# A change to a kernel

A Trainium2 kernel in raw Bass. Each change is traced through the code before it is run; then its result is given, and at the end why.

## The inputs

From the reference program:

~~~python
kernel_name = 'mk_vit_tower_d2_tok_img768_r4_1c9512'
~~~

The reference program's inputs, by name, type and shape:

~~~text
x: float32 [16, 3, 96, 96]
L0_tok_W_proj: float32 [192, 768]
L0_tok_b_proj: float32 [192]
L0_attn_gamma: float32 [192]
L0_attn_beta: float32 [192]
L0_attn_w_qkv: float32 [192, 2304]
L0_attn_w_out: float32 [768, 192]
L0_attn_b_out: float32 [192]
L0_ffn_w_in: float32 [1024, 192]
L0_ffn_g_in: float32 [192]
L0_ffn_w_out: float32 [192, 512]
L0_ffn_g_out: float32 [512]
L1_attn_qkv_weight: float32 [576, 192]
L1_attn_q_bias: float32 [192]
L1_attn_v_bias: float32 [192]
L1_attn_proj_weight: float32 [192, 192]
L1_attn_proj_bias: float32 [192]
L1_attn_ttt_lr_weight: float32 [12, 1, 192]
L1_attn_ttt_lr_bias: float32 [12, 1]
L1_attn_ttt_norm_weight: float32 [12, 16]
L1_attn_ttt_norm_bias: float32 [12, 16]
L1_attn_W1: float32 [12, 16, 16]
L1_attn_b1: float32 [12, 1, 16]
L1_ffn_gate_w: float32 [8, 192]
L1_ffn_w13: float32 [8, 1024, 192]
L1_ffn_w2: float32 [8, 192, 512]
L1_ffn_norm_w: float32 [8, 192]
~~~

## The kernel

This version passes the check below. Parts that the changes do not touch are left out, as marked.

~~~python
import math
from contextlib import ExitStack
import numpy as np
import concourse.bass as bass
from concourse import mybir
F32, F16, U32 = mybir.dt.float32, mybir.dt.float16, mybir.dt.uint32
ALU, ACT, AX = mybir.AluOpType, mybir.ActivationFunctionType, mybir.AxisListType
B, NP, D = 16, 36, 192
T = B * NP
CPP = 768
KC = CPP // 128
NT = -(-T // 128)
HF = D // 2
AH, AD = 12, 64
HP = AH // 2
PAIRS = B // 2
FH = 512
TH, TD = 12, 16
G3 = 3
TT = -(-B // G3)
TR = G3 * NP
E, CAP = 8, int(math.ceil(1.25 * 2 * T / 8))
# ... lines 23 to 26 left out
QCOLS = ((0, T // 2 + 64 - NP), (T // 2 + 64 - NP, T))
PARTS = ((0, 0), (0, 1), (1, 0))
MAGIC = 12582912.0
TABLES = ("tri", "iota", "iota8", "slot", "rowbase", "spare", "early", "tid", "bmask", "hsel", "bd")
# ... lines 31 to 37 left out
def rows_of(i):
    return min(128, T - 128 * i)
def tower(nc, d, out):
    ctx = ExitStack()
    with ctx:
        def sb(name, shape, dt=F32):
            return ctx.enter_context(nc.sbuf_tensor(name, shape, dt))
        def sem(name):
            return ctx.enter_context(nc.semaphore(name))
# ... lines 47 to 96 left out
        sg = carve(at, 4, FH)
# ... lines 98 to 151 left out
        xc = sb("xc", [128, NT, D])
# ... lines 153 to 155 left out
        def row(name, r=128):
            o, n = ROWS[name]
            return rows[0:r, o:o + n]
# ... lines 159 to 168 left out
        bmask = sb("bmask", [TR, G3])
        hsel = sb("hsel", [HF, 2, TH])
        bd = sb("bd", [HF + 1, HF])
        stage_a, stage2 = sb("stage_a", [128, 4 * FH]), sb("stage2", [128, 4, D])
        stage13 = stage_a[0:HF, :].rearrange("p (j n) -> p j n", j=2)
        woraw = arenaK[:, K_W:K_W + HP * D].rearrange("p (k n) -> p k n", k=HP)
        wiq, w2q = sb("wiq", [HF, 2, 2 * FH], F16), sb("w2q", [128, 4, D], F16)
        wa = sb("wa", [HF, 2, 2 * D])
        wb = sb("wb", [HF, 2, 2 * D + TH])
        wkn = sb("wkn", [HF, 2, D])
        w1s = sb("w1s", [HF, 2, TD])
        bdw1 = sb("bdw1", [HF + 1, 2, HF])
        wpj = sb("wpj", [HF, 2, D])
        gateT = sb("gateT", [HF, 2, E])
        st, mv = sb("st", [128, NT, 6]), sb("mv", [128, NT, 2])
        arg, rs, half_ = sb("arg", [128, 2 * NT]), sb("rs", [128, 2 * NT]), sb("mhalf", [128, 2 * NT])
        mx, sm, ri = sb("mx", [128, 2, AH]), sb("sm", [128, 2, AH]), sb("ri", [128, 2, AH])
        am, c1, qs = sb("am", [128, NT]), sb("c1", [128, NT]), sb("qs", [128, NT])
        am2, c2, ssq = sb("am2", [128, NT]), sb("c2", [128, NT]), sb("ssq", [128, NT])
        wsum, mw, sw, mwd = sb("wsum", [128, 2]), sb("mw", [128, 2]), sb("sw", [128, 2]), sb("mwd", [128, 2])
        tail = 4 * (EW13 + EW2)
        hv = [arenaV[0:TR, tail + TT * TH * n:tail + TT * TH * (n + 1)] for n in range(6)]
        sig = arenaV[0:TR, tail + TT * TH * 6:tail + TT * TH * 7].rearrange("p (t h) -> p t h", t=TT)
        rowb = rows[0:TR, 0:2 * D + TH]
        gam2, b1c = row("b_out", TR), row("b1", TR)
        wmean = sb("wmean", [HF, 2])
# ... lines 195 to 201 stand in the diff
        dve_s, act_s, pool_s = sem("dve_step"), sem("act_step"), sem("pool_step")
        ln_arg, ln_pow, ln_x = sem("ln_arg"), sem("ln_pow"), sem("ln_x")
        ld = {}
        def loaded(name):
            name = "tables" if name in TABLES else name
            if name not in ld:
                ld[name] = sem(f"loaded_{name}")
            return ld[name]
# ... lines 210 to 217 stand in the diff
        negated = sem("expert_hi_negated")
        x_hi, x_lo, wv_hi, wv_lo, wqk_hi, wqk_lo, wo_hi, wo_lo = (sem(n) for n in (
            "patch_hi", "patch_lo", "wv_hi", "wv_lo", "wqk_hi", "wqk_lo", "wo_hi", "wo_lo"))
        xn_hi, xn_lo, q_hi, k_hi, v_hi, p_hi, p_lo, ao_hi = (sem(n) for n in (
            "xn_hi", "xn_lo", "q_hi", "k_hi", "v_hi", "p_hi", "p_lo", "ao_hi"))
        tt_sq, tt_var, tt_sqrt, tt_sig, tt_g = (sem(n) for n in (
            "ttt_square", "ttt_var", "ttt_sqrt", "ttt_sigmoid", "ttt_grad"))
        tw_hi, tw_lo, x1_hi = (sem(n) for n in ("ttt_weight_hi", "ttt_weight_lo", "ttt_x_hi"))
        z_squared, e_done, o_done = (sem(n) for n in ("ttt_z_squared", "ttt_rstd_spread", "ttt_out"))
        mk_done, lam, ex1, cw_done, xs_f, xs_hi, xs_done = (sem(n) for n in (
            "mask_done", "logit_gap", "gap_exp", "cw_done", "xs_scaled", "xs_hi", "xs_lo"))
        oh_done, oht_done, z_hi, act_hi, act_lo, yp_done = (sem(n) for n in (
            "onehot", "onehotT", "z_hi", "act_hi", "act_lo", "y_split"))
        cleared, placed, x_stored, picked, tok_done, get_done = (sem(n) for n in (
            "scratch_cleared", "zero_made", "x_rows_stored", "choices_onehot", "tokens_marked", "get_index"))
        gathered = [sem(f"rows_of_choice{x}_gathered") for x in range(2)]
        zr_loaded = [sem(f"rows_of_expert{e}_loaded") for e in range(E)]
        y_stored = [sem(f"y_of_expert{e}_stored") for e in range(E)]
        fin, stored = sem("output_ready"), sem("output_stored")
        use, count = {}, [0] * 8
        ring = [0, list(range(8))]
        def plan(*key, at=None):
            if at is None:
                at = ring[1][ring[0] % len(ring[1])]
                ring[0] += 1
            use[key] = (at, count[at])
            count[at] += 1
# ... lines 245 to 256 left out
        for s in range(PAIRS + 4):
            if 0 <= s - 4:
                plan("PV", s - 4)
            if 0 <= s - 3 < PAIRS:
                plan("PT", s - 3, 0)
                plan("PT", s - 3, 1)
            if s < 3:
                for hp in (2 * s, 2 * s + 1):
                    plan("k", hp, 1)
# ... lines 266 to 273 stand in the diff
        idle_from = count[IDLE]
        ring = [0, [b for b in range(8) if b != IDLE]]
        FFN_ORDER = [("xiT", 0), ("xiT", 1), ("xiT", 2), ("gate", 0), ("gate", 1), ("xiT", 3), ("xiT", 4)] + [
# ... lines 277 to 351 left out
        class Steps:
            def __init__(self, eng, s):
                self.eng, self.s, self.n = eng, s, 0
            def do(self, ins):
                ins.then_inc(self.s, 1)
                self.n += 1
            def settle(self):
                if self.n:
                    self.eng.wait_ge(self.s, self.n)
            def then(self, ins):
                self.do(ins)
                self.settle()
        def expert_high(pool, e):
            if e == 0:
                wait_full(pool, "PV", PAIRS - 1)
            if e == E - 1:
                wait_full(pool, "proj", NT - 1)
            nc.gpsimd.dma_start(w13p[e][:, 0], d["w13"][:, e]).then_inc(expert_loaded[e], 16)
            nc.gpsimd.dma_start(w2p[e][:, 0], d["w2"][:, e]).then_inc(expert_loaded[e], 16)
        def negate_high(act, e):
            act.wait_ge(expert_loaded[e], 32)
            nc.scalar.activation(w13p[e][:, 1], w13p[e][:, 0], ACT.Copy, scale=-1.0).then_inc(negated, 1)
            nc.scalar.activation(w2p[e][:, 1], w2p[e][:, 0], ACT.Copy, scale=-1.0).then_inc(negated, 1)
        def expert_low(pool, e):
            pool.wait_ge(negated, 2 * e + 2)
            nc.gpsimd.dma_start(w13p[e][:, 1], d["w13"][:, e], accum_op=ALU.add).then_inc(expert_loaded[e], 16)
            nc.gpsimd.dma_start(w2p[e][:, 1], d["w2"][:, e], accum_op=ALU.add).then_inc(expert_loaded[e], 16)
        block = ctx.enter_context(nc.Block())
        @block.sync
        def _(sp):
            def load(dst, name, src=None):
                sp.dma_start(dst, d[name] if src is None else src).then_inc(loaded(name), 16)
            for k in range(KC):
                sp.dma_start(xraw[:, k, :], d["xT"][:, k, :]).then_inc(loaded(f"x{k}"), 16)
                sp.dma_start(wpraw[:, k, :], d["wpT"][:, k, :]).then_inc(loaded(f"x{k}"), 16)
# ... lines 387 to 433 left out
        def _(pe):
# ... lines 435 to 446 left out
            pe.wait_ge(loaded("idh"), 16)
            def x_transposed(key, ln, tiles=range(NT)):
                pe.wait_ge(loaded("idf"), 16)
# ... lines 450 to 485 left out
            def output_projection(i):
                pe.wait_ge(wo_lo, 1)
                r = rows_of(i)
                wait_evac(pe, "PV", min(PAIRS - 1, (128 * (i + 1) - 1) // 72))
                bk = claim(pe, "wo", i)
                for hp in range(HP):
                    for n, (a_, w_) in enumerate(PARTS):
                        ins = mm(bk[0:r, 0:D], aoT[:, a_, hp, 128 * i:128 * i + r], woT[:, w_, hp, :],
                                 start=hp + n == 0, stop=hp == HP - 1 and n == 2)
                fills(ins, "wo", i)
# ... lines 496 to 520 left out
            for s in range(PAIRS + 4):
# ... lines 522 to 524 left out
                if 0 <= p < PAIRS:
# ... lines 526 to 530 left out
                        fills(ins, "PT", p, c)
                if s < 3:
                    for hp in (2 * s, 2 * s + 1):
# ... lines 534 to 541 stand in the diff
                for _ in range(n):
                    mm(bank[IDLE][:, :], idh[:, :], tri[:, 0:1].broadcast_to([128, 512]), start=True, stop=True)
            pe.wait_ge(free[IDLE], idle_from)
            pe.wait_ge(loaded("tri"), 16)
            keep_awake(20)
            def xi_transposed(i):
                r = rows_of(i)
                bk = claim(pe, "xiT", i)
                pe.wait_ge(q_ready, i + 1)
# ... lines 551 to 554 left out
            def gate_up(i):
                r = rows_of(i)
                pe.wait_ge(wq_done, 2)
                wait_evac(pe, "xiT", i)
                for key, o in (("gate", FH), ("up", 0)):
                    bk = claim(pe, key, i)
                    for j in range(2):
                        ins = mm(bk[0:r, :], xiT[:, j, 128 * i:128 * i + r], wiq[:, j, o:o + FH], start=j == 0, stop=j == 1)
                    fills(ins, key, i)
            for key, i in FFN_ORDER:
                (xi_transposed if key == "xiT" else gate_up)(i)
# ... lines 566 to 572 stand in the diff
                    ins = mm(bk[0:HF, D * c + HF * j:D * c + HF * j + HF], wkn[:, j, HF * c:HF * c + HF], bdw1[0:HF, j, :],
                             start=True, stop=True)
            fills(ins, "wz")
            for i in range(NT):
# ... lines 577 to 580 left out
                pe.wait_ge(yi_done, i + 1)
# ... lines 582 to 599 left out
            def ttt_linear(grp):
                for key, w, o, n in (("B", wb16, 0, 2 * D + TH), ("A", wa16, D, D)):
# ... lines 602 to 618 left out
            pe.wait_ge(loaded("tables"), 16 * len(TABLES))
            pe.wait_ge(zeroed, 4)
            def weight_gradient(t):
                pe.wait_ge(tt_g, t // 3 + 1)
                wait_evac(pe, "A", t)
                for j in range(2):
                    bk = claim(pe, "gW", t, j)
                    for b in range(G3):
                        ins = mm(bk[0:HF + 1, HF * b:HF * b + HF], Km[:, G3 * t + b, j, :], GG[:, t, HF * j:HF * j + HF],
                                 start=True, stop=True)
# ... lines 629 to 635 stand in the diff
                for j in range(2):
                    wait_evac(pe, "gW", u, j)
                bk = claim(pe, "Z", u)
                for j in range(2):
                    mm(bk[0:HF, TR * j:TR * j + TR], bdw1[:, j, :], q32[:, j, TR * u:TR * u + TR], start=True, stop=False)
# ... lines 641 to 646 left out
            for n in range(2):
# ... lines 648 to 655 left out
                for t in range(3):
                    pe.wait_ge(z_squared, 3 * n + t + 1)
                    for j in range(2):
                        ins = mm(bk[0:TR, TH * t:TH * t + TH], sqf[:, t, j, :], hsel[:, j, :], start=j == 0, stop=j == 1)
# ... lines 660 to 669 left out
            pe.wait_ge(loaded("wpj"), 16)
# ... lines 671 to 686 left out
            pe.wait_ge(loaded("gateT"), 16)
# ... lines 688 to 697 left out
            pe.wait_ge(loaded("tables"), 16 * len(TABLES))
# ... lines 699 to 816 left out
        def _(dve):
            st_ = Steps(dve, dve_s)
            v = nc.vector
            def stats(i, A, c, second=None):
# ... lines 821 to 825 left out
                v.tensor_scalar(arg[0:r, i:i + 1], mv[0:r, i, 1:2], A, c, ALU.mult, ALU.add).then_inc(ln_arg, 1)
            def normalise(n, i, last=True):
                r = rows_of(i)
                dve.wait_ge(ln_pow, n)
                ins = v.tensor_scalar(xc[0:r, i, :], h[0:r, i, :], mv[0:r, i, 0:1], rs[0:r, i:i + 1], ALU.subtract, ALU.mult)
                if last:
                    ins.then_inc(ln_x, 1)
                return ins
            for k in range(KC):
                dve.wait_ge(x_hi, 2 * k + 2)
                v.tensor_tensor(xpT[:, 1, k, :], xraw[:, k, :], xpT[:, 0, k, :], ALU.subtract).then_inc(x_lo, 1)
                v.tensor_tensor(wp16[:, 1, k, :], wpraw[:, k, :], wp16[:, 0, k, :], ALU.subtract).then_inc(x_lo, 1)
            dve.wait_ge(loaded("rows"), 16)
# ... lines 839 to 848 left out
            v.tensor_tensor(wqkv[:, 1, :, 1536:], wqkvraw[:, :, 1536:], wqkv[:, 0, :, 1536:], ALU.subtract).then_inc(wv_lo, 1)
            for i in range(NT):
                r = rows_of(i)
                dve.wait_ge(xn_hi, i + 1)
                v.tensor_tensor(x16[:, 1, :, 128 * i:128 * i + r], xnT[:, :, 128 * i:128 * i + r],
                                x16[:, 0, :, 128 * i:128 * i + r], ALU.subtract).then_inc(xn_lo, 1)
            for n in range(2):
                dve.wait_ge(wqk_hi, n + 1)
                o = slice(768 - 768 * n, 1536 - 768 * n)
                v.tensor_tensor(wqkv[:, 1, :, o], wqkvraw[:, :, o], wqkv[:, 0, :, o], ALU.subtract).then_inc(wqk_lo, 1)
            dve.wait_ge(loaded("w_in"), 16)
            dve.wait_ge(loaded("w_out2"), 16)
            v.tensor_reduce(wsum[0:HF, 0:1], stage13[:, :, :], AX.XY, ALU.add, apply_absolute_value=True).then_inc(wq_part, 1)
            v.tensor_reduce(wsum[:, 1:2], stage2[:, :, :], AX.XY, ALU.add, apply_absolute_value=True).then_inc(wq_part, 1)
            for i in range(NT):
                r = rows_of(i)
                for c in range(2):
                    bk = wait_full(dve, "v", i, c)
                    dve.wait_ge(v_hi, 2 * i + c + 1)
                    frees(v.tensor_tensor(v_sb[0:r, i, 6 * c:6 * c + 6, :, 1], bk[0:r, 0:384].rearrange("p (h c) -> p h c", h=6),
                                          v_sb[0:r, i, 6 * c:6 * c + 6, :, 0], ALU.subtract), "v", i, c)
# ... lines 870 to 872 left out
            st_.settle()
            wait_evac(dve, "wmean")
            st_.do(v.reciprocal(sw[:], mw[:]))
            st_.then(v.tensor_scalar(mwd[:], mw[:], 1.0 / 127.0, None, ALU.mult))
            def kq_low(hp, n):
                bk = wait_full(dve, "k", hp, n)
                dve.wait_ge(k_hi, HP * n + hp + 1)
                for x in range(2):
                    o = slice(64 * x, 64 * x + 64)
                    ins = v.tensor_tensor(Kbd[o, 1, hp, 8 * n:8 * n + 8, NP * x:NP * x + NP],
                                          bk[o, 0:288].rearrange("p (b k) -> p b k", k=NP),
                                          Kbd[o, 0, hp, 8 * n:8 * n + 8, NP * x:NP * x + NP], ALU.subtract)
# ... lines 885 to 887 left out
                o = slice(*QCOLS[n])
                frees(v.scalar_tensor_tensor(out=qT[:, 1, hp, o], in0=bk[:, 0:o.stop - o.start], scalar=AD ** -0.5,
                                             in1=qT[:, 0, hp, o], op0=ALU.mult, op1=ALU.subtract), "q", hp, n)
# ... lines 891 to 921 stand in the diff
                r = rows_of(i)
                bk = wait_full(dve, "wo", i)
                frees(v.tensor_tensor(h[0:r, i, :], bk[0:r, 0:D], h[0:r, i, :], ALU.add), "wo", i)
                wait_evac(dve, "wo", i)
                stats(i, 1.0 + 1e-6, 1e-11)
            dve.wait_ge(hbias, 1)
            for s in range(PAIRS + 4):
                p = s - 1
                if 0 <= p < PAIRS:
                    dve.wait_ge(exped, p + 1)
                    st_.then(v.tensor_reduce(sm[:, p % 2, :], P[:, p % 3, :].rearrange("p (h k) -> p h k", k=NP), AX.X, ALU.add))
                    if p >= 2:
                        dve.wait_ge(normed, p - 1)
                    v.reciprocal(ri[:, p % 2, :], sm[:, p % 2, :]).then_inc(rinved, 1)
                if s < PAIRS:
                    bk = wait_full(dve, "S", s)
                    sv = bk[:, 0:432].rearrange("p (h k) -> p h k", k=NP)
                    st_.then(v.tensor_reduce(mx[:, s % 2, :], sv, AX.X, ALU.max))
                    if s >= 3:
                        dve.wait_ge(p_lo, s - 2)
                    frees(v.tensor_tensor(P[:, s % 3, :].rearrange("p (h k) -> p h k", k=NP), sv,
                                          mx[:, s % 2, :].unsqueeze(2).broadcast_to([128, AH, NP]), ALU.subtract), "S", s)
                p = s - 2
                if 0 <= p < PAIRS:
# ... lines 946 to 948 left out
                    v.tensor_tensor(P16[:, p % 2, 1, :], P[:, p % 3, :], P16[:, p % 2, 0, :], ALU.subtract).then_inc(p_lo, 1)
# ... lines 950 to 953 left out
                if 0 <= p:
# ... lines 955 to 957 left out
                    frees(v.tensor_tensor(aoT[:, 1, :, o], bk[:, 0:432].rearrange("p (h q) -> p h q", h=HP), aoT[:, 0, :, o],
                                          ALU.subtract), "PV", p)
                if s == 3:
                    st_.then(v.tensor_scalar(stage2[:], stage2[:], sw[:, 1:2], 1.0, ALU.mult, ALU.min))
                    v.tensor_scalar(stage2[:], stage2[:], -1.0, MAGIC, ALU.max, ALU.add).then_inc(wq_sum, 1)
                if s == 4:
                    st_.then(v.tensor_scalar(stage13[:], stage13[:], sw[0:HF, 0:1], 1.0, ALU.mult, ALU.min))
                if s == 5:
                    v.tensor_scalar(stage13[:], stage13[:], -1.0, MAGIC, ALU.max, ALU.add).then_inc(wq_sum, 1)
# ... lines 967 to 1002 stand in the diff
                    bk = wait_full(dve, "up", i)
                    wait_evac(dve, "gate", i)
                    if i >= 3:
                        dve.wait_ge(sq_done, i - 2)
                        dve.wait_ge(yg_done, i - 2)
                    frees(v.scalar_tensor_tensor(out=y[0:r, i % 3, :], in0=bk[0:r, :], scalar=c1[0:r, i:i + 1],
                                                 in1=sg[0:r, i % 4, :], op0=ALU.mult, op1=ALU.mult), "up", i)
                if 0 <= s - 2 < NT:
                    i, r = s - 2, rows_of(s - 2)
                    dve.wait_ge(pow2, i + 1)
# ... lines 1013 to 1022 stand in the diff
                    v.tensor_scalar(arg[0:r, NT + i:NT + i + 1], ssq[0:r, i:i + 1], 1.0 / FH, 1e-6, ALU.mult, ALU.add).then_inc(arg2, 1)
                    dve.wait_ge(yg_done, i + 1)
                    st_.do(v.tensor_reduce(am2[0:r, i:i + 1], sg[0:r, i % 4, :], AX.X, ALU.max, apply_absolute_value=True))
                if s == 3:
                    bk = wait_full(dve, "wz")
                    frees(v.tensor_copy(wb[:, :, D:2 * D], bk[0:HF, 0:2 * D].rearrange("p (c n) -> p c n", c=2)), "wz")
                if s == 7:
                    dve.wait_ge(tw_hi, 2)
                    v.tensor_tensor(wb16[:, 1], wb[:, :, :], wb16[:, 0], ALU.subtract).then_inc(tw_lo, 1)
                if 0 <= s - 4:
# ... lines 1033 to 1038 left out
                    if i >= 1:
                        normalise(2 * NT + i, i - 1)
            normalise(3 * NT, NT - 1)
            for i in range(NT):
# ... lines 1043 to 1045 left out
                frees(v.tensor_tensor(xnp[:, 1, :, 128 * i:128 * i + r], bk[0:HF, 0:256].rearrange("p (j n) -> p j n", j=2)[:, :, 0:r],
                                      xnp[:, 0, :, 128 * i:128 * i + r], ALU.subtract), "x1T", i)
            NH3 = 3 * TH
            def heads(ap, n):
                return ap[:, n * NH3:(n + 1) * NH3]
            def flat(x, n):
                return x[:, 3 * n:3 * n + 3, :].rearrange("p t (h c) -> p (t h) c", c=TD)
            def bc(ap):
                return ap.unsqueeze(2).broadcast_to([TR, NH3, TD])
# ... lines 1055 to 1058 left out
            def key_variance(n):
# ... lines 1060 to 1062 left out
                v.tensor_scalar(a, a, 1.0 / TD, 1e-6, ALU.mult, ALU.add).then_inc(tt_var, 1)
# ... lines 1064 to 1080 left out
            def gradient(n):
# ... lines 1082 to 1092 left out
                st_.do(v.tensor_reduce(heads(hv[3], n), gg, AX.X, ALU.add))
                st_.settle()
                st_.then(v.tensor_reduce(heads(hv[4], n), sq, AX.X, ALU.add))
                st_.do(v.tensor_scalar(heads(hv[4], n), heads(hv[4], n), 1.0 / TD, None, ALU.mult))
                st_.do(v.tensor_scalar(heads(hv[3], n), heads(hv[3], n), 1.0 / TD, None, ALU.mult))
                st_.settle()
                dve.wait_ge(tt_sig, n + 1)
                st_.do(v.scalar_tensor_tensor(out=heads(hv[5], n), in0=r_, scalar=-1.0 / (TD * NP),
                                              in1=sig[:, 3 * n:3 * n + 3, :].rearrange("p t h -> p (t h)"), op0=ALU.mult, op1=ALU.mult))
                st_.then(v.tensor_tensor(sq, xh, bc(heads(hv[4], n)), ALU.mult))
                st_.then(v.tensor_tensor(gg, gg, sq, ALU.subtract))
                st_.then(v.tensor_tensor(gg, gg, bc(heads(hv[3], n)), ALU.subtract))
                v.tensor_tensor(gg, gg, bc(heads(hv[5], n)), ALU.mult).then_inc(tt_g, 1)
            def state_variance(n):
                bk = wait_full(dve, "var", n)
                frees(v.tensor_scalar(heads(hv[0], n), bk[0:TR, 0:NH3], 1.0 / TD, 1e-6, ALU.mult, ALU.add), "var", n)
            def rstd_spread(n):
                head_rstd(n, 2 + n + 1)
                rb = heads(hv[1], n).rearrange("p (t h) -> p t h", h=TH).unsqueeze(3).broadcast_to([TR, 3, TH, TD])
                v.tensor_copy(E32[:, 3 * n:3 * n + 3, :].rearrange("p t (h c) -> p t h c", c=TD), rb).then_inc(e_done, 1)
            def output(n):
# ... lines 1114 to 1120 left out
                for j in range(2):
                    c = slice(3 * TR * n, 3 * TR * (n + 1))
                    wait_evac(dve, "R", n, j)
                    ins = v.scalar_tensor_tensor(out=xnT[:, j, c].rearrange("p (t n) -> p t n", t=3),
                                                 in0=q32[0:HF, j, c].rearrange("p (t n) -> p t n", t=3),
                                                 scalar=cols[:, 6 + j:7 + j], in1=zT[:, g_, j, :], op0=ALU.add, op1=ALU.add)
# ... lines 1127 to 1132 stand in the diff
            linear(1)
            key_variance(1)
            for t in range(3):
# ... lines 1136 to 1145 left out
            st_.settle()
            dve.wait_ge(hbias, 2)
            for i in range(NT):
# ... lines 1149 to 1153 left out
                if i >= 1:
                    normalise(3 * NT + i, i - 1)
            normalise(4 * NT, NT - 1)
            for i in range(NT):
                r = rows_of(i)
                v.tensor_scalar(xs[0:r, i, :], h[0:r, i, :], mv[0:r, i, 0:1], rs[0:r, NT + i:NT + i + 1],
                                ALU.subtract, ALU.mult).then_inc(xs_f, 1)
# ... lines 1161 to 1164 left out
            st_.settle()
# ... lines 1166 to 1171 left out
            v.tensor_tensor(wts[:, :, 0], top[:, :, 1], top[:, :, 0], ALU.subtract).then_inc(lam, 1)
            st_.settle()
            st_.then(v.tensor_copy(topf[:], topi[:]))
            dve.wait_ge(loaded("tables"), 16 * len(TABLES))
# ... lines 1176 to 1181 left out
            def x_low(tiles):
                for i in tiles:
                    r = rows_of(i)
                    dve.wait_ge(xs_hi, i + 1)
                    v.tensor_tensor(xsp[0:r, 1, i, :], xs[0:r, i, :], xsp[0:r, 0, i, :], ALU.subtract).then_inc(xs_done, 1)
# ... lines 1187 to 1195 left out
            dve.wait_ge(loaded("tables"), 16 * len(TABLES))
# ... lines 1197 to 1230 left out
            def activated_low(e):
# ... lines 1232 to 1234 left out
                v.tensor_tensor(actp2[e % 2][:, 1], actf[:, :, :], actp2[e % 2][:, 0], ALU.subtract).then_inc(act_lo, 1)
            def routing_weights():
# ... lines 1237 to 1248 left out
                v.tensor_tensor(cwp[:, :, :, 1], cw[:], cwp[:, :, :, 0], ALU.subtract).then_inc(cw_done, 1)
# ... lines 1250 to 1273 left out
            def y_weighed(e):
# ... lines 1275 to 1285 left out
                v.tensor_tensor(yp2[n][:, 1], yf[:, :, :], yp2[n][:, 0], ALU.subtract).then_inc(yp_done, 1)
# ... lines 1287 to 1337 left out
        def _(act):
# ... lines 1339 to 1343 left out
            for k in range(KC):
                act.wait_ge(loaded(f"x{k}"), 32)
                a(xpT[:, 0, k, :], xraw[:, k, :], ACT.Copy).then_inc(x_hi, 1)
                a(wp16[:, 0, k, :], wpraw[:, k, :], ACT.Copy).then_inc(x_hi, 1)
            act.wait_ge(loaded("cols"), 16)
            act.wait_ge(loaded("wv"), 16)
            a(wqkv[:, 0, :, 1536:], wqkvraw[:, :, 1536:], ACT.Copy).then_inc(wv_hi, 1)
            act.wait_ge(loaded("wk"), 16)
            a(wqkv[:, 0, :, 768:1536], wqkvraw[:, :, 768:1536], ACT.Copy).then_inc(wqk_hi, 1)
            for i in range(NT):
                r = rows_of(i)
                bk = wait_full(act, "xnT", i)
                for j in range(2):
                    ins = a(xnT[:, j, 128 * i:128 * i + r], bk[0:HF, 128 * j:128 * j + r], ACT.Identity,
                            scale=cols[:, j:j + 1], bias=cols[:, 2 + j:3 + j])
# ... lines 1359 to 1361 left out
            act.wait_ge(loaded("wq"), 16)
# ... lines 1363 to 1369 left out
            def kq_high(hp, n):
# ... lines 1371 to 1377 left out
                c0, c1 = QCOLS[n]
                a(qT[:, 0, hp, c0:c1], bk[:, 0:c1 - c0], ACT.Copy, scale=AD ** -0.5).then_inc(q_hi, 1)
# ... lines 1380 to 1382 left out
            for s in range(PAIRS + 4):
                p = s - 2
                if 0 <= p < PAIRS:
# ... lines 1386 to 1395 left out
                if 0 <= p < PAIRS:
# ... lines 1397 to 1400 left out
                if s < PAIRS:
# ... lines 1402 to 1404 left out
                if 0 <= p < PAIRS:
# ... lines 1406 to 1410 left out
                if s == 5:
                    act.wait_ge(loaded("woT"), 16)
                    a(woT[:, 0], woraw, ACT.Copy).then_inc(wo_hi, 1)
# ... lines 1414 to 1423 stand in the diff
            def xi_quantised(tiles):
                for i in tiles:
                    r = rows_of(i)
                    act.wait_ge(x_round, i + 1)
                    a(xi[0:r, i, :], xc[0:r, i, :], ACT.Identity, bias=nmagic[0:r, 0:1]).then_inc(q_ready, 1)
# ... lines 1429 to 1432 left out
                            bk[0:HF, :].bitcast(F16)[:, 0:256].rearrange("p (j n) -> p j n", j=2)[:, :, 0:r], ACT.Copy), "xiT", i)
            xi_quantised(range(3))
            for s in range(NT + 3):
# ... lines 1436 to 1441 stand in the diff
                if 0 <= s - 1 < NT:
                    i, r = s - 1, rows_of(s - 1)
                    wait_evac(act, "up", i)
                    if i >= 1:
                        act.wait_ge(sq_done, i)
                    a(junk[0:r, :], y[0:r, i % 3, :], ACT.Square, accum_out=ssq[0:r, i:i + 1]).then_inc(sq_done, 1)
                if 0 <= s - 3:
# ... lines 1449 to 1451 left out
                        wait_full(act, "down", i - 2)
                    frees(a(yiT[:, i % 2, :, 0:r], bk[:, :].bitcast(F16)[:, 0:512].rearrange("p (m n) -> p m n", m=4)[:, :, 0:r],
# ... lines 1454 to 1472 stand in the diff
                    ins = a(Km[:, G3 * t + b, :, 0:HF], bk[0:TR, 0:D].rearrange("p (j n) -> p j n", j=2), ACT.Copy,
                            scale=bmask[:, b:b + 1])
# ... lines 1475 to 1495 left out
            act.wait_ge(loaded("tables"), 16 * len(TABLES))
# ... lines 1497 to 1539 left out
            def z_high(e):
# ... lines 1541 to 1546 left out
                a(zp2[e % 2][:, 0, 1, :], bk[0:HF, CAP:2 * CAP], ACT.Copy, scale=nw[:, 1, e:e + 1]).then_inc(z_hi, 1)
# ... lines 1548 to 1572 left out
            for s in range(E):
# ... lines 1574 to 1585 left out
                if s < 3:
                    negate_high(act, 5 + s)
        @block.gpsimd
        def _(pool):
            st_ = Steps(pool, pool_s)
            g = nc.gpsimd
            g.memset(half_[:], -0.5).then_inc(pool_s, 1)
            g.memset(zero[:], 0.0).then_inc(placed, 1)
            st_.n += 1
# ... lines 1595 to 1600 stand in the diff
            g.memset(arenaK[:, 0:K_W], 0.0).then_inc(zeroed, 1)
            def power(sem_in, n, i, o, sem_out):
                r = rows_of(i)
                pool.wait_ge(sem_in, n)
                g.tensor_tensor(rs[0:r, o + i:o + i + 1], arg[0:r, o + i:o + i + 1], half_[0:r, 0:1], ALU.pow).then_inc(sem_out, 1)
            def weight_low(n, w, w16):
                pool.wait_ge(tw_hi, n + 1)
                g.tensor_tensor(w16[:, 1], w[:, :, :], w16[:, 0], ALU.subtract).then_inc(tw_lo, 1)
            for i in range(NT):
                power(ln_arg, i + 1, i, 0, ln_pow)
# ... lines 1611 to 1615 left out
            pool.wait_ge(loaded("rows"), 16)
            for i in range(NT):
                r = rows_of(i)
                ins = g.tensor_tensor(h[0:r, i, :], h[0:r, i, :], row("b_out", r), ALU.add)
                if i < NT - 1:
                    st_.do(ins)
            ins.then_inc(hbias, 1)
            for p in range(PAIRS):
# ... lines 1624 to 1634 stand in the diff
                    i, r = s, rows_of(s)
                    wait_evac(pool, "up", i)
# ... lines 1637 to 1643 stand in the diff
            pool.wait_ge(ln_x, 2 * NT)
            for i in range(NT):
                r = rows_of(i)
                ins = g.tensor_tensor(h[0:r, i, :], h[0:r, i, :], row("pb", r), ALU.add)
# ... lines 1648 to 1651 left out
            pool.wait_ge(loaded("tables"), 16 * len(TABLES))
            for t in range(TT):
                st_.do(g.tensor_copy(Km[:, G3 * t:G3 * t + G3, :, HF], bmask[:, :].unsqueeze(2).broadcast_to([TR, G3, 2])))
# ... lines 1655 to 1660 stand in the diff
                pool.wait_ge(ln_arg, 3 * NT + i + 1)
                both = [x[0:r, :].rearrange("p (x n) -> p x n", x=2)[:, :, i] for x in (rs, arg, half_)]
                g.tensor_tensor(both[0], both[1], both[2], ALU.pow).then_inc(ln_pow, 1)
# ... lines 1664 to 1670 left out
            for e in range(1, E):
# ... lines 1672 to 1674 left out
                if e == 1:
                    expert_low(pool, 2)
                    expert_low(pool, 3)
                if e == 2:
                    expert_high(pool, E - 1)
                if 3 <= e < E - 1:
                    expert_low(pool, e + 1)
# ... lines 1682 to 1711 left out
        "wa": tiles(qkv[0:2 * D].T, HF),
        "wvT": tiles(qkv[2 * D:].T, HF),
        "wkn": tiles(qkv[D:2 * D], HF),
        "lrT": tiles(x["L1_attn_ttt_lr_weight"].reshape(TH, D).T, HF),
        "w1s": tiles(x["L1_attn_W1"].reshape(D, TD), HF),
# ... lines 1717 to 1747 left out
~~~

## The check

Each version is built for the chip and then run in the instruction-level simulator with its race detector on. The run must end, and the outputs must be finite and agree with the reference within bounds. A version can fail by a data race, a semaphore race, a deadlock, NaN or inf, wrong values, a read of memory that it has not written, or a refusal by the build. The simulator fills memory that was never written with NaN and refuses most reads of bytes that still belong to an earlier tile.

## Change 1, to the kernel above

~~~diff
--- before.py
+++ after.py
@@ -195,7 +195,7 @@
         b1m = sb("b1m", [TR, TH])
         cws, cwx = sb("cws", [SH, len(LATE), 2]), sb("cwx", [SH, len(LATE), 2, 2])
         warm = sb("warm", [128, 1])
-        ones, nmagic = sb("ones", [128, 1]), sb("nmagic", [128, 1])
+        ones, nmagic, pmagic = sb("ones", [128, 1]), sb("nmagic", [128, 1]), sb("pmagic", [128, 1])
         kw = sb("kw", [128, NT])
         free = [sem(f"bank{i}_evacuated") for i in range(8)]
         full = [sem(f"bank{i}_filled") for i in range(8)]
@@ -210,8 +210,9 @@
         zeroed = sem("zeroed")
         v_stored, vbd_loaded = sem("v_stored"), [sem(f"v_of_pair{p}_loaded") for p in range(PAIRS)]
         exped, rinved, normed, hbias = sem("exped"), sem("rinved"), sem("normed"), sem("hbias")
-        x_round, q_ready, yg_done, sq_done, arg2, pow2, y_round, yi_done = (sem(n) for n in (
-            "xi_rounded", "xi_quantised", "y_times_g", "ysq_done", "y_arg", "y_pow", "y_rounded", "yi_quantised"))
+        rows_made = sem("ttt_rows_made")
+        x_round, q_ready, yg_done, sq_done, arg2, pow2, y_scale, c1_done, yi_done = (sem(n) for n in (
+            "xi_rounded", "xi_quantised", "y_times_g", "ysq_done", "y_arg", "y_pow", "y_scale", "c1_done", "yi_quantised"))
         wq_part, wq_sum, wq_done = sem("weight_sums"), sem("weights_rounded"), sem("weights_quantised")
         bdw1_done = sem("bdw1_done")
         expert_loaded = [sem(f"expert{e}_loaded") for e in range(E)]
@@ -266,8 +267,8 @@
                     plan("q", hp, 1)
             if s + 1 < PAIRS:
                 plan("S", s + 1)
-            if s >= PAIRS + 1:
-                plan("wo", s - PAIRS - 1)
+            if PAIRS <= s < PAIRS + 3:
+                plan("wo", s - PAIRS)
         for i in range(3, NT):
             plan("wo", i)
         IDLE = ring[1][ring[0] % 8]
@@ -534,8 +535,8 @@
                         keys_queries(hp, 1)
                 if s + 1 < PAIRS:
                     scores(s + 1)
-                if s >= PAIRS + 1:
-                    output_projection(s - PAIRS - 1)
+                if PAIRS <= s < PAIRS + 3:
+                    output_projection(s - PAIRS)
             for i in range(3, NT):
                 output_projection(i)
             def keep_awake(n):
@@ -566,7 +567,7 @@
                 if (key, i) == ("xiT", 2):
                     keep_awake(3)
             bk = claim(pe, "wz")
-            pe.wait_ge(bdw1_done, 1)
+            pe.wait_ge(bdw1_done, 2)
             pe.wait_ge(loaded("wkn"), 16)
             for c in range(2):
                 for j in range(2):
@@ -629,7 +630,7 @@
                     fills(ins, "gW", t, j)
             def new_state(u):
                 if u == 0:
-                    pe.wait_ge(bdw1_done, 2)
+                    pe.wait_ge(bdw1_done, 3)
                     for j in range(2):
                         for n in range(2):
                             wait_evac(pe, "Q", j, n)
@@ -891,31 +892,20 @@
             dve.wait_ge(zeroed, 1)
             for hp in range(HP):
                 kq_low(hp, 0)
-            def ttt_weights():
-                for name in ("w1s", "bd", "wvT", "wa", "bmask"):
+            def state_weights():
+                for name in ("w1s", "bd"):
                     dve.wait_ge(loaded(name), 16)
+                st_.do(v.tensor_reduce(b1m[:], row("b1", TR).rearrange("p (a b) -> p a b", b=TD), AX.X, ALU.add))
                 st_.then(v.tensor_reduce(wmean[:, :], w1s[:, :, :], AX.X, ALU.add))
+                st_.do(v.tensor_scalar(b1m[:], b1m[:], 1.0 / TD, None, ALU.mult))
                 st_.then(v.tensor_scalar(wmean[:, :], wmean[:, :], 1.0 / TD, None, ALU.mult))
+                st_.do(v.tensor_tensor(b1c[:].rearrange("p (a b) -> p a b", b=TD), row("b1", TR).rearrange("p (a b) -> p a b", b=TD),
+                                       b1m[:].unsqueeze(2).broadcast_to([TR, TH, TD]), ALU.subtract))
                 st_.then(v.tensor_tensor(w1s[:, :, :], w1s[:, :, :], wmean[:, :].unsqueeze(2).broadcast_to([HF, 2, TD]), ALU.subtract))
                 for j in range(2):
-                    ins = v.tensor_tensor(bdw1[0:HF, j, :].rearrange("p (a b) -> p a b", b=TD),
-                                          w1s[:, j, :].unsqueeze(1).broadcast_to([HF, HF // TD, TD]),
-                                          bd[0:HF, :].rearrange("p (a b) -> p a b", b=TD), ALU.mult)
-                    if j == 0:
-                        st_.do(ins)
-                ins.then_inc(bdw1_done, 1)
-                st_.do(v.tensor_tensor(wb[:, :, 0:D], wa[:, :, D:2 * D], wb[:, :, D:2 * D], ALU.subtract))
-                st_.do(v.tensor_tensor(gam2[:], row("tg", TR), row("tg", TR), ALU.mult))
-                st_.do(v.tensor_tensor(rowb[:, 0:D], row("tb", TR), row("vb", TR), ALU.subtract))
-                st_.do(v.tensor_reduce(b1m[:], row("b1", TR).rearrange("p (a b) -> p a b", b=TD), AX.X, ALU.add))
-                st_.settle()
-                st_.do(v.tensor_scalar(b1m[:], b1m[:], 1.0 / TD, None, ALU.mult))
-                st_.do(v.tensor_tensor(rowb[:, 0:D], rowb[:, 0:D], row("tg", TR), ALU.mult))
-                for j in range(2):
-                    st_.do(v.tensor_tensor(wb[:, j, 0:D], wb[:, j, 0:D], row("tg", HF), ALU.mult))
-                st_.settle()
-                st_.then(v.tensor_tensor(b1c[:].rearrange("p (a b) -> p a b", b=TD), row("b1", TR).rearrange("p (a b) -> p a b", b=TD),
-                                         b1m[:].unsqueeze(2).broadcast_to([TR, TH, TD]), ALU.subtract))
+                    v.tensor_tensor(bdw1[0:HF, j, :].rearrange("p (a b) -> p a b", b=TD),
+                                    w1s[:, j, :].unsqueeze(1).broadcast_to([HF, HF // TD, TD]),
+                                    bd[0:HF, :].rearrange("p (a b) -> p a b", b=TD), ALU.mult).then_inc(bdw1_done, 1)
                 st_.do(v.tensor_copy(rowb[:, D:2 * D], b1c[:]))
                 v.tensor_copy(bdw1[HF:HF + 1, :, :].rearrange("p j n -> p (j n)"), b1c[HF:HF + 1, :]).then_inc(bdw1_done, 1)
             def residual(i):
@@ -967,36 +957,30 @@
                 if s == PAIRS - 1:
                     dve.wait_ge(wo_hi, 1)
                     v.tensor_tensor(woT[:, 1], woraw, woT[:, 0], ALU.subtract).then_inc(wo_lo, 1)
-                if s >= PAIRS + 2:
-                    residual(s - PAIRS - 2)
-                if s == PAIRS + 2:
-                    ttt_weights()
-            residual(2)
-            residual(3)
-            for i in range(3):
-                st_.do(normalise(NT + i + 1, i, last=False))
-            residual(4)
+                if s == PAIRS + 1:
+                    state_weights()
+                if s >= PAIRS + 1:
+                    residual(s - PAIRS - 1)
             for g0, g1 in ((0, 3), (3, NT)):
                 c = slice(g0, g1)
-                if g0:
-                    for i in range(g0, g1):
-                        st_.do(normalise(NT + i + 1, i, last=False))
-                st_.settle()
                 for i in range(g0, g1):
                     r = rows_of(i)
-                    st_.do(v.tensor_tensor(xc[0:r, i, :], xc[0:r, i, :], row("g_in", r), ALU.mult))
+                    if g0:
+                        residual(i)
+                    st_.settle()
+                    st_.then(v.scalar_tensor_tensor(out=xc[0:r, i, :], in0=h[0:r, i, :], scalar=mv[0:r, i, 0:1], in1=row("g_in", r),
+                                                    op0=ALU.subtract, op1=ALU.mult))
+                    st_.do(v.tensor_reduce(am[0:r, i:i + 1], xc[0:r, i, :], AX.X, ALU.max, apply_absolute_value=True))
+                dve.wait_ge(ln_pow, NT + g1)
                 st_.settle()
-                for i in range(g0, g1):
-                    r = rows_of(i)
-                    st_.do(v.tensor_reduce(am[0:r, i:i + 1], xc[0:r, i, :], AX.X, ALU.max, apply_absolute_value=True))
-                st_.settle()
+                st_.then(v.tensor_tensor(am[:, c], am[:, c], rs[:, c], ALU.mult))
                 st_.then(v.tensor_scalar(am[:, c], am[:, c], 1e-5, None, ALU.max))
-                st_.do(v.tensor_scalar(c1[:, c], am[:, c], mwd[:, 0:1], None, ALU.mult))
                 st_.then(v.reciprocal(qs[:, c], am[:, c]))
-                st_.then(v.tensor_scalar(qs[:, c], qs[:, c], 127.0, None, ALU.mult))
+                st_.then(v.scalar_tensor_tensor(out=qs[:, c], in0=qs[:, c], scalar=127.0, in1=rs[:, c], op0=ALU.mult, op1=ALU.mult))
                 for i in range(g0, g1):
                     r = rows_of(i)
                     v.tensor_scalar(xc[0:r, i, :], xc[0:r, i, :], qs[0:r, i:i + 1], MAGIC, ALU.mult, ALU.add).then_inc(x_round, 1)
+                v.tensor_scalar(c1[:, c], am[:, c], mwd[:, 0:1], None, ALU.mult).then_inc(c1_done, 1)
             for s in range(NT + 4):
                 if s < NT:
                     i, r = s, rows_of(s)
@@ -1013,10 +997,9 @@
                     st_.settle()
                     rr = rs[0:r, NT + i:NT + i + 1]
                     st_.then(v.tensor_scalar(am2[0:r, i:i + 1], am2[0:r, i:i + 1], rr, 1e-5, ALU.mult, ALU.max))
+                    st_.then(v.reciprocal(qs[0:r, i:i + 1], am2[0:r, i:i + 1]))
+                    v.tensor_scalar(qs[0:r, i:i + 1], qs[0:r, i:i + 1], 127.0, rr, ALU.mult, ALU.mult).then_inc(y_scale, 1)
                     st_.do(v.tensor_scalar(c2[0:r, i:i + 1], am2[0:r, i:i + 1], mwd[0:r, 1:2], None, ALU.mult))
-                    st_.then(v.reciprocal(qs[0:r, i:i + 1], am2[0:r, i:i + 1]))
-                    st_.then(v.tensor_scalar(qs[0:r, i:i + 1], qs[0:r, i:i + 1], 127.0, rr, ALU.mult, ALU.mult))
-                    v.tensor_scalar(sg[0:r, i % 4, :], sg[0:r, i % 4, :], qs[0:r, i:i + 1], MAGIC, ALU.mult, ALU.add).then_inc(y_round, 1)
                 if 0 <= s - 1 < NT:
                     i, r = s - 1, rows_of(s - 1)
                     dve.wait_ge(sq_done, i + 1)
@@ -1127,6 +1110,7 @@
                     if j == 0:
                         st_.do(ins)
                 ins.then_inc(o_done, 1)
+            dve.wait_ge(rows_made, 1)
             linear(0)
             key_variance(0)
             gradient(0)
@@ -1414,10 +1398,8 @@
                 if s == 6:
                     act.wait_ge(wq_sum, 1)
                     a(w2q[:], stage2[:], ACT.Identity, bias=nmagic[:, 0:1]).then_inc(wq_done, 1)
-                if s == 8:
-                    act.wait_ge(wq_sum, 2)
-                    a(wiq[:], stage13[:], ACT.Identity, bias=nmagic[0:HF, 0:1]).then_inc(wq_done, 1)
-            negate_high(act, 0)
+            act.wait_ge(wq_sum, 2)
+            a(wiq[:], stage13[:], ACT.Identity, bias=nmagic[0:HF, 0:1]).then_inc(wq_done, 1)
             table(ACT.Silu)
             act.wait_ge(loaded("wa"), 16)
             a(wa16[:, 0], wa[:, :, :], ACT.Copy).then_inc(tw_hi, 1)
@@ -1436,6 +1418,7 @@
                 if s < NT:
                     i, r = s, rows_of(s)
                     bk = wait_full(act, "gate", i)
+                    act.wait_ge(c1_done, 1 if i < 3 else 2)
                     frees(a(sg[0:r, i % 4, :], bk[0:r, :], ACT.Silu, scale=c1[0:r, i:i + 1]), "gate", i)
                 if s == 0:
                     xi_quantised(range(3, NT))
@@ -1454,19 +1437,22 @@
                             ACT.Copy), "yiT", i)
                 if 0 <= s - 2 < NT:
                     i, r = s - 2, rows_of(s - 2)
-                    act.wait_ge(y_round, i + 1)
+                    act.wait_ge(y_scale, i + 1)
+                    st_.then(a(sg[0:r, i % 4, :], sg[0:r, i % 4, :], ACT.Identity, bias=pmagic[0:r, 0:1], scale=qs[0:r, i:i + 1]))
                     if i >= 2:
                         wait_full(act, "yiT", i - 2)
                     a(yi[0:r, i % 2, :], sg[0:r, i % 4, :], ACT.Identity, bias=nmagic[0:r, 0:1]).then_inc(yi_done, 1)
                 if s == 6:
                     wait_evac(act, "wz")
                     act.wait_ge(loaded("lrT"), 16)
+                    act.wait_ge(rows_made, 1)
                     a(wb16[:, 0], wb[:, :, :], ACT.Copy).then_inc(tw_hi, 1)
             for i in range(NT):
                 r = rows_of(i)
                 bk = wait_full(act, "x1T", i)
                 a(xnp[:, 0, :, 128 * i:128 * i + r], bk[0:HF, 0:256].rearrange("p (j n) -> p j n", j=2)[:, :, 0:r],
                   ACT.Copy).then_inc(x1_hi, 1)
+            negate_high(act, 0)
             def k_masked(t):
                 bk = wait_full(act, "A", t)
                 for b in range(G3):
@@ -1595,6 +1581,7 @@
             st_.do(g.memset(ones16[:], 1.0))
             st_.do(g.memset(ones[:], 1.0))
             st_.do(g.memset(nmagic[:], -MAGIC))
+            st_.do(g.memset(pmagic[:], MAGIC))
             st_.do(g.memset(am[:], 0.0))
             st_.do(g.memset(qT[:, :, :, T:], 0.0))
             st_.settle()
@@ -1624,11 +1611,19 @@
                 pool.wait_ge(rinved, p + 1)
                 pv = P[:, p % 3, :].rearrange("p (h k) -> p h k", k=NP)
                 g.tensor_tensor(pv, pv, ri[:, p % 2, :].unsqueeze(2).broadcast_to([128, AH, NP]), ALU.mult).then_inc(normed, 1)
-            expert_high(pool, 0)
+            for name in ("wvT", "wa", "tables"):
+                pool.wait_ge(loaded(name), 16 * len(TABLES) if name == "tables" else 16)
+            st_.do(g.tensor_tensor(rowb[:, 0:D], row("tb", TR), row("vb", TR), ALU.subtract))
+            st_.do(g.tensor_tensor(gam2[:], row("tg", TR), row("tg", TR), ALU.mult))
+            st_.then(g.tensor_tensor(wb[:, :, 0:D], wa[:, :, D:2 * D], wb[:, :, D:2 * D], ALU.subtract))
+            for j in range(2):
+                st_.do(g.tensor_tensor(wb[:, j, 0:D], wb[:, j, 0:D], row("tg", HF), ALU.mult))
+            st_.then(g.tensor_tensor(rowb[:, 0:D], rowb[:, 0:D], row("tg", TR), ALU.mult))
+            pool.sem_inc(rows_made, 1)
             for i in range(NT):
                 power(ln_arg, NT + i + 1, i, 0, ln_pow)
             weight_low(0, wa, wa16)
-            for e in range(1, E - 1):
+            for e in range(E - 1):
                 expert_high(pool, e)
             for s in range(NT + 1):
                 if s < NT:
@@ -1637,7 +1632,6 @@
                     g.tensor_tensor(sg[0:r, i % 4, :], y[0:r, i % 3, :], row("g_out", r), ALU.mult).then_inc(yg_done, 1)
                 if s >= 1:
                     power(arg2, s, s - 1, NT, pow2)
-            expert_low(pool, 0)
             for i in range(NT):
                 power(ln_arg, 2 * NT + i + 1, i, 0, ln_pow)
             g.memset(xnp[:, :, :, T:], 0.0).then_inc(zeroed, 1)
@@ -1655,6 +1649,7 @@
             st_.do(g.memset(q32[0:HF, :, T:], 0.0))
             st_.settle()
             g.memset(q32[HF:HF + 1, :, :], 1.0).then_inc(zeroed, 1)
+            expert_low(pool, 0)
             expert_low(pool, 1)
             for i in range(NT):
                 r = rows_of(i)
~~~

### Trace

1. Hunks in order.
 - `pmagic` [128,1] is added.
 - `rows_made`, `y_scale` and `c1_done` are new semaphores; `y_round` goes.
 - Plan and PE: `wo` 0..2 move from s=9..11 to s=8..10.
 - PE waits on `bdw1_done` become 2 and 3.
 - DVE: `ttt_weights` shrinks to `state_weights` at s=9, and residuals move to s=9..11, with 3 and 4 inside group 2. Quantisation now works on the unnormalised `(h-mean)*g_in`, and `am` and `qs` are multiplied by `rs`. `c1` moves last.
 - y rounding moves from DVE to ACT.
 - DVE waits for `rows_made` before `linear(0)`.
 - ACT: `wiq` comes after the loop, `negate_high(act, 0)` after x1T, and there are new waits on `c1_done` and `rows_made`.
 - Pool: memset of `pmagic`; products into `rowb`, `gam2` and `wb`; `expert_high` from e=0; `expert_low(pool, 0)` later.

2. New names. `g.memset(pmagic[:], MAGIC)` sits before the same `st_.settle()` as `nmagic`, so it is settled before Pool goes on to `zeroed`, which feeds the later chain. [128,1] of F32 is 4 bytes per partition, too little for a space sum. The semaphores grow by two net.

3. PE and plan order. PE s=8 does PV 4, PT 5, then wo 0, which needs evacuation of PV min(7, 127//72)=1, done at DVE s=5. s=9: wo 1 needs PV 3. s=10: wo 2 needs PV 383//72=5, evacuated at DVE s=9. wo 3 and 4 need PV 7, evacuated at s=11. `wo_lo` comes at DVE s=7 and `wo_hi` at ACT s=5. DVE residual(0) at s=9 reads a bank that PE fills at s=8. Both plan and PE place wo after S, under the same condition. No cycle appears.

4. `bdw1_done`. The two column halves each increment, giving 2, and the last-row copy gives 3. wz waits for 2 and uses only `bdw1[0:HF]`; `new_state` waits for 3. The counts match. The unsettled `st_.do(v.tensor_tensor(b1c...` is followed by `st_.then(... w1s ...)`, which waits for both, so the b1c copies read finished data.

5. Do the tables arrive? `dve.wait_ge(loaded("bd"), 16)` maps to the shared `tables` semaphore, which receives 16 per table. By the Trainium skill's DMA page, only the full amount proves landing when DMAs share a count. Whether bd has landed at 16 depends on the load order in unseen lines 387-433, so this stays open; the change moves the read one s earlier and drops the waits on `wvT` and `wa` before it. Pool waits for all 176.

6. Pool's row work. Does writing `gam2`, which is the b_out row, cross its last read? The last hbias add is waited for by DVE (`hbias`, 1), then `rinved` releases Pool, so it is ordered. `wb[:, :, 0:D]` is settled by `then` before the tg product, and the last `then` covers everything before `pool.sem_inc(rows_made, 1)`. The later DVE write of `wb[:, :, D:2D]` follows its wait on `ln_pow`, which Pool raises after those steps. ACT waits for `rows_made` before `wb16[:, 0]`.

7. Could DVE's `v.tensor_copy(rowb[:, D:2*D], b1c[:])` at s=9 cross Pool's reads of tb, vb or tg? Pool starts after `rinved` 8, raised at DVE s=8, so the two are concurrent. Whether columns D:2D hold one of those rows depends on `ROWS`, which is left out. The old code read all of them first on DVE. This is possible but not shown.

8. Quantisation, first group (0,3). Tiles have 128 rows. `h` and `mv` were settled inside `stats` before `arg`; `am` columns 0..2 are written in full. DVE waits for `ln_pow` NT+3=8; Pool has written `rs[0:128, 0..2]`. `am*rs`, max, reciprocal and 127*rs/am are algebraically the old scale, since rs is positive. `c1` uses the normalised am. Fine.

9. Second group (3,5). T=576, so `rows_of(4)` = 576-512 = 64. The new line is `v.tensor_tensor(am[:, c], am[:, c], rs[:, c], ALU.mult)`, with all 128 partitions and c=3:5. Who wrote `rs[64:128, 4]`? `power` writes `rs[0:r, o + i...]`, that is rows 0..63 of column 4, in round 1 as well as here. `rs` is its own `sb("rs", [128, 2 * NT])` and no carve. Pool's initial memsets are fully printed: half_, zero, ones16, ones, nmagic, pmagic, am, qT, arenaK. `am` is cleared in full; `rs` is not. The later `both` form is also cut at `x[0:r, :]`.

10. Did the old code already read those rows? Its printed reads of rs were all cut at `0:r`, as in `rs[0:r, i:i + 1]` in normalise and `rr = rs[0:r, ...]`; the quantisation's full-partition operands were only am, c1, qs and mwd, seeded by the am memset and full writes. So the read of the upper half of column 4 is new. `scalar_tensor_tensor(out=qs[:, c] ... in1=rs[:, c])` repeats it. An unseen write, perhaps in DVE 839-848 or Pool 1611-1615, cannot be excluded, but nothing printed writes these bytes. The fill is NaN, so am rows 64..127 would become 0*NaN if the read were let through. Those rows never reach the outputs, as consumers use `0:r`, but the access itself touches memory never written.

11. y path. DVE writes `qs` for i and increments `y_scale`; ACT waits for i+1, scales sg in place, settles, then adds nmagic into yi. The fused ACT form is scale*x + MAGIC, the same rounding intent. DVE has read sg for am2 before the increment. Slot i%4 is next written by ACT itself. Good.

12. `c1_done`. It is raised after `x_round` in each group: ACT wants 1 for i<3, else 2, and DVE raises both before its s loop. DVE's own use of c1 for up follows `wait_evac(dve, "gate", i)`, itself behind ACT's wait. Ordered.

13. Experts. `negated` 2 now comes after ACT's x1T loop. Pool's `expert_low(pool, 0)` comes after the 2*NT powers that x1T needs and after the memsets, so Pool does not block its supplier. `expert_high` 0..6 precedes it and raises `expert_loaded[0]` to 32.

14. Weighing. The count changes, the residual schedule and the ACT move hold. The rowb overlap and the tables count rest on unseen lines. The one fault the printed lines show on every schedule is the read of `rs[64:128, 4]` in group (3,5). The forecast is a failure by a read of never-written memory; the same bytes might be reported as NaN on the way.

Verdict before the run: it reads memory that it has not written, or goes out of bounds (chance of passing: 14 in 100).

### Result

The version read memory that it had not written, or went out of bounds.

~~~text
RuntimeError: Attempt to read data for sbuf tensor rs (id: 44) accessed memory that's partially uninitialized
~~~

## Trying a fix

Steps 9 and 10 found it: the tensor `rs` in the message is read at full height by `rs[:, c]` for c=3:5, while `power` fills rows 0..63 of column 4. Clearing `rs` beside `am` before the settle serves both new reads; the message gives no rows.

~~~diff
--- before.py
+++ after.py
@@ -1584,4 +1584,5 @@
             st_.do(g.memset(pmagic[:], MAGIC))
             st_.do(g.memset(am[:], 0.0))
+            st_.do(g.memset(rs[:], 0.0))
             st_.do(g.memset(qT[:, :, :, T:], 0.0))
             st_.settle()
~~~

The clear settles on Pool before its first `power`, and DVE waits for `ln_pow`, so it is ordered before every read. Rows 64..127 of column 4 then give am 1e-5 and qs 0, both finite and unused. The Pool step count grows inside `Steps` and no space is added. What remains is a second fault that the first hid, above all `rowb` columns D:2D against Pool's reads of tb, vb and tg, or the `tables` count. Chance of passing: 77 in 100.

The patched version passed the check.

The run confirms that clearing `rs` ends the refused read and that the outputs still agree; the patched version was not run on a chip. The patch cures the fault: the never-written bytes that both full-height operands read now hold 0. It keeps the whole change and gives up no overlap that the printed lines show, at the price of one more Pool memset. The risks named for `rowb` and `tables` gave no report in this run, which does not prove them absent.

## Why change 1 failed

The deciding rule comes from the check: a DVE instruction's read of bytes never written is refused, whether or not a result uses them. Before the change the printed lines read `rs` only as `rs[0:r, ...]`, the height that `power` writes, and the full-height operand `am` had its own memset.

On a chip (not run) only the spare rows would hold leftovers. The operations are per partition, and the printed consumers of `c1` and `qs` that feed the result take `0:r`, so only the checker objects.

The trace in hindsight. The forecast before the run was right, and by the real cause. Steps 9 and 10 decided it, and both hold: one asks who writes the spare rows, the other shows that the printed old lines never read them.

Steps 5 and 7 rested on left-out lines: the load order behind `loaded("bd")`, and the layout in `ROWS`. Both places stand unchanged in the patched version. The simulator reported neither there, which says nothing about the chip. Step 8 took the settling inside `stats` from lines not printed. Step 10's reserve about an unseen write to `rs` is settled by the message: no such write filled all that was read.

To carry over. When a change replaces per-tile `0:r` operands with one full-height operation over columns, check for the short last tile that every input tensor, not just the one already cleared, has its unused rows written.
